# A change to a kernel

A Trainium2 kernel in raw Bass. Each change is traced through the code before it is run; then its result is given, and at the end why.

## The inputs

From the reference program:

~~~python
kernel_name = 'mk_cond_seq_d2_seqx_r8_58cd03'
~~~

The reference program's inputs, by name, type and shape:

~~~text
x: float32 [2, 512, 128]
cond_1024: float32 [2, 128]
L0_cond_ln1_g: float32 [128]
L0_cond_ln1_b: float32 [128]
L0_cond_ln2_g: float32 [128]
L0_cond_ln2_b: float32 [128]
L0_cond_ada_w: float32 [128, 768]
L0_cond_ada_b: float32 [768]
L0_cond_grid_wq: float32 [128, 128]
L0_cond_grid_wk: float32 [128, 128]
L0_cond_grid_wv: float32 [128, 128]
L0_cond_grid_wo: float32 [128, 128]
L0_cond_reg_wq: float32 [128, 128]
L0_cond_reg_wk: float32 [128, 128]
L0_cond_reg_wv: float32 [128, 128]
L0_cond_reg_wo: float32 [128, 128]
L0_cond_ent_wq: float32 [128, 128]
L0_cond_ent_wk: float32 [128, 128]
L0_cond_ent_wv: float32 [128, 128]
L0_cond_ent_wo: float32 [128, 128]
L0_cond_sem_wq: float32 [128, 128]
L0_cond_sem_wk: float32 [128, 128]
L0_cond_sem_wv: float32 [128, 128]
L0_cond_sem_wo: float32 [128, 128]
L0_cond_fus_wg: float32 [512, 4]
L0_cond_fus_bg: float32 [4]
L0_cond_fus_wo: float32 [128, 128]
L0_cond_ffn_w1: float32 [128, 512]
L0_cond_ffn_w2: float32 [512, 128]
L0_cond_ffn_w3: float32 [128, 512]
L1_cond_norm_g: float32 [128]
L1_cond_norm_b: float32 [128]
L1_cond_Wq: float32 [128, 128]
L1_cond_bq: float32 [128]
L1_cond_Wk: float32 [128, 128]
L1_cond_bk: float32 [128]
L1_cond_Wv: float32 [128, 128]
L1_cond_bv: float32 [128]
L1_cond_emb_W: float32 [128, 256]
L1_cond_emb_b: float32 [256]
L1_cond_sn_g: float32 [128]
L1_cond_sn_b: float32 [128]
L1_cond_out_W: float32 [128, 128]
L1_cond_out_b: float32 [128]
~~~

## The kernel

This version passes the check below. Parts that the changes do not touch are left out, as marked.

~~~python
from contextlib import ExitStack
import concourse.bass as bass
from concourse import mybir
F32 = mybir.dt.float32
BF16 = mybir.dt.bfloat16
ALU = mybir.AluOpType
ACT = mybir.ActivationFunctionType
AX = mybir.AxisListType
P = 128
B, S, D = 2, 512, 128
T = B * S
NT = T // P
QT = S // P
H, DH = 16, 8
G = 4
NG = H // G
F = 512
FT = F // P
SCALE = 1.0 / DH ** 0.5
TERMS = 6
DATA = TERMS * DH
MROW = 64
OUTS = 16 * 2 * 3
ROWS = MROW + 3 * G
STEPS = 2 * B * NG
VW = 32
LOOPED = STEPS // 4 - 1
C_GAIN, C_BIAS, C_NG, C_NB, C_BK, C_COND, C_ADA, C_END = 0, 3, 6, 7, 8, 9, 11, 17
A_W, A_GW, A_ID, A_HM, A_LM, A_END = 17, 17 + 768, 17 + 1024, 17 + 1152, 17 + 1280, 17 + 1304
R_G, R_BQ, R_BV, R_OB, R_COND, R_FB, R_END = 0, 256, 384, 512, 640, 896, 900
W_WO, W_FWO, W_FWG, W_W1, W_W3, W_W2, W_QV, W_K, W_OUT, W_END = (
    0, 512, 640, 656, 1168, 1680, 2192, 2448, 2576, 2704)
def program(nc, x, pk_a, pk_b, pk_c, rows, cst_bf, stk_c, stk_o, out):
    ctx = ExitStack()
    with ctx:
        def sb(name, shape, dt=F32):
            return ctx.enter_context(nc.sbuf_tensor(name, shape, dt))
        def sem(name):
            return ctx.enter_context(nc.semaphore(name))
        qk_dram = [[nc.dram_tensor(f"qk_{t}{s}", [B * NG, G, DH, TERMS, S], BF16).ap() for s in "kq"] for t in "gs"]
        v_dram = [nc.dram_tensor(f"v_{t}", [B * NG, P, QT * G * VW], F32).ap() for t in "gs"]
        x_sb = sb("x_sb", [P, NT, D])
        pa = sb("pa", [P, A_END])
        wb = sb("wb", [P, 1536])
        wc = sb("wc", [P, W_END])
# ... lines 46 to 49 left out
        nxs = sb("nxs", [P, B, S])
        v32 = sb("v32", [P, 2, B, NG, QT, G * VW])
        vb = sb("vb", [P, 4, QT, G * VW])
# ... lines 53 to 59 left out
        mprt = sb("mprt", [P, 2, QT, 3, G], BF16)
# ... lines 61 to 71 left out
        gr = sb("gr", [P, B, 2 * D])
        ls = sb("ls", [P, 5 * NT * H])
        lsm = sb("lsm", [P, 2, NT * H])
        wop = sb("wop", [P, B, 4, D + 4])
        a_buf = parts_mem[:, :, :, :, :].rearrange("p a b c d -> p (a b c d)")[:, 0:8192].bitcast(F32) \
            .rearrange("p (n g s) -> p n g s", n=2, g=G)
        kvf = kv[:, :, :, :, :].rearrange("p a b c d -> p (a b c d)")
        resid = [kvf[:, 0:1024], kvf[:, 1024:2048]]
        xh1 = kvf[:, 2048:3072].rearrange("p (t d) -> p t d", t=NT)
        v32f = v32[:, :, :, :, :, :].rearrange("p a b c d e -> p (a b c d e)")
        prod = v32f[:, 0:5120]
        o_loc = v32f[:, 5120:7168].rearrange("p (a t d) -> p a t d", a=2, t=NT)
        woT_sb = oev[:, :].rearrange("p (i c) -> p i c", i=4)
        ident = pa[:, A_ID:A_ID + P]
        hmask = pa[:, A_HM:A_HM + P]
        lmask = pa[:, A_LM:A_LM + 3 * NT]
        ident_b, diag_b = cb[:, 0:P], cb[:, P:2 * P]
        ps = ctx.enter_context(nc.psum_tensor("ps", [P, 8, 512], F32))
        LOCAL_BANKS = (2, 4, 5, 6)
        def bank(i):
            return ps[:, i, :]
        names = """x_in pa_in wb_in wo_in wc_in rw_in cst_in grid0_out sem0_out grid1_out sem1_out v_out out_done
          dve_chain act_chain gp_chain tanh_c siluT silb_ready ada_mm gr_mm ga_ready gr_ready var1 rstd1 xh1_ready xT1
          nx_ready nxs_ready pads qk_mm part1 resid1 part2 part3 tok_mm tok_act ones_set
          primed s_ready s_max split_step m_split mt_ready mt_evac st_ready st_free a_free o_evac ot_ready o_norm o_rec
          loc_scores loc_soft loc_exp loc_sum loc_norm loc_out
          woT woT_sb fold_mm fold_sb oT oT_sb p_mm logits gate_exp x1_done
          var2 rstd2 xh2_ready xT2 nx2 h_mm h_tanh h_v u_ready y_mm x2_done
          var3 rstd3 xh3_ready xT3 nx3 qv_mm k_mm q_max qv_ready q_exp q_ready k_max k_exp kt_mm kt_sb ctx_mm ctx_sb qT qT_sb
          yl_mm var4 rstd4 xh4_ready xT4 h4 h4_tanh u4 z_mm o_ready gb_ready""".split()
        sm = {n: sem(n) for n in names}
        load_done = [sem(f"load_done{u}") for u in range(4)]
        v_done = [sem(f"v_done{u}") for u in range(4)]
        m_done = [sem(f"m_done{u}") for u in range(4)]
        def chainer(eng, s):
            count = [0]
            def link(ins):
                count[0] += 1
                ins.then_inc(s, 1)
                eng.wait_ge(s, count[0])
            return link
# ... lines 113 to 116 left out
        def _(sp):
            sp.dma_start(x_sb[:, :, :], x.rearrange("b (t p) d -> p (b t) d", p=P)).then_inc(sm["x_in"], 16)
            sp.dma_start(pa[:, :], pk_a).then_inc(sm["pa_in"], 16)
            sp.dma_start(wb[:, :], pk_b).then_inc(sm["wb_in"], 16)
            stk_r = stk[:, :, :, :, :].rearrange("r a b c d -> r (a b c d)")
            sp.dma_start(stk_r[DATA:MROW, :], stk_c).then_inc(sm["cst_in"], 16)
            sp.dma_start(stk_r[MROW:ROWS, :], stk_o).then_inc(sm["cst_in"], 16)
            sp.dma_start(cb[:, :], cst_bf).then_inc(sm["cst_in"], 16)
            sp.dma_start(rw[:, :], rows).then_inc(sm["rw_in"], 16)
            def parts_out(ty, b):
                for side in range(2):
                    sp.wait_ge(sm["part3"], 2 * ty + side + 1)
                    dst = qk_dram[ty][side].rearrange("(b g) h d j q -> b (g h d) j q", b=B)[b]
                    for j0, n, first in ((0, 3, 0), (3, 2, 1 - side), (5, 1, 2 - 2 * side)):
                        own = n if side else 1
                        src = parts_mem[:, 2 * ty + side, first:first + own, b, :]
                        sp.dma_start(dst[:, j0:j0 + n, :], src if side else src.broadcast_to([P, n, S])) \
                            .then_inc(qk_out[ty][b], 16)
            def v_to_dram():
                sp.wait_ge(sm["tok_act"], 3 * NT)
                sp.wait_ge(sm["ones_set"], 1)
                for ty in range(2):
                    for bb in range(B):
                        dst = v_dram[ty].rearrange("(b g) p c -> b p g c", b=B)[bb]
                        src = v32[:, ty, bb].rearrange("p g k c -> p g (k c)")
                        sp.dma_start(dst, src).then_inc(sm["v_out"], 16)
            def load_v(u, bg):
                sp.dma_start(vb[:, u, :, :].rearrange("p k c -> p (k c)"),
                             v_dram[u % 2][bass.ds(bg, 1)].rearrange("o p c -> (o p) c")).then_inc(v_done[u], 16)
            def load(u, bg):
                for side in range(2):
                    src = qk_dram[u % 2][side].rearrange("n h d j q -> n (d j) h q")
                    sp.dma_start(stk[0:DATA, u, side, :, :], src[bass.ds(bg, 1)].rearrange("o r h q -> (o r) h q")) \
                        .then_inc(load_done[u], 16)
                sp.dma_start(stk[MROW:ROWS, u, 1, :, :].rearrange("r h q -> r (h q)"), stk_o[:, G * S:2 * G * S]) \
                    .then_inc(load_done[u], 16)
            def max_rows(step, u):
                sp.wait_ge(sm["mt_evac"], step + 1)
                sp.dma_start(stk[MROW:ROWS, u, 1, :, :],
                             mrow[:, u % 2, :].unsqueeze(1).broadcast_to([3 * G, G, S])).then_inc(m_done[u], 16)
            for ty in range(2):
                parts_out(ty, 0)
# ... lines 159 to 161 left out
            v_to_dram()
            sp.dma_start(wc[:, 0:W_W1], pk_c[:, 0:W_W1]).then_inc(sm["wo_in"], 16)
            for u in range(2, 4):
                load(u, 1)
# ... lines 166 to 171 left out
            for b in range(2):
                sp.wait_ge(qk_out[b][1], OUTS)
            sp.dma_start(wc[:, W_W1:W_END], pk_c[:, W_W1:W_END]).then_inc(sm["wc_in"], 16)
            def steps(it, last):
                for u in range(4):
                    n = 4 * it + u
                    if not (last and u == 3):
                        max_rows(n + 1, (u + 1) % 4)
                    if not last:
                        sp.wait_ge(sm["a_free"], 2 + 4 * (n + 1))
                        load(u, 2 * (it + 1) + u // 2)
                        load_v(u, 2 * (it + 1) + u // 2)
# ... lines 184 to 192 left out
        def _(gp):
# ... lines 194 to 198 left out
            def inv_std(k, eps, t0, t1, var, ready):
                gp.wait_ge(*var)
                link(gp.tensor_scalar(rstd[:, k, t0:t1], mv[:, k, t0:t1, 1], eps, None, ALU.add))
                gp.tensor_tensor(rstd[:, k, t0:t1], rstd[:, k, t0:t1], mhalf[:, t0:t1], ALU.pow).then_inc(ready, 1)
            inv_std(0, 1e-6, 0, NT, (sm["var1"], 1), sm["rstd1"])
            gp.wait_ge(sm["nx_ready"], 2)
            for par in range(2):
                gp.tensor_copy(nxs[:, :, par::2], nxb[:, :, 1 - par::2]).then_inc(sm["nxs_ready"], 1)
            gp.wait_ge(sm["tok_act"], 6 * NT)
            gp.wait_ge(sm["v_out"], 16 * 2 * B)
            pv = prod.rearrange("p (n t d) -> p n t d", n=5, t=NT)
# ... lines 210 to 214 left out
            link(gp.tensor_tensor(pg[:, :, 0:2], pg[:, :, 0:2], pg[:, :, 2:4], ALU.add))
            gp.tensor_tensor(ls[:, :].unsqueeze(2), pg[:, :, 0:1], pg[:, :, 1:2], ALU.add).then_inc(sm["loc_scores"], 1)
            gp.wait_ge(sm["loc_norm"], 1)
            for n in range(5):
# ... lines 219 to 252 left out
        gbs = ql[:, 1].rearrange("p t d -> p (t d)")
        def max_evac(act, step, par):
            act.wait_ge(sm["mt_ready"], step + 1)
            act.activation(mrow[:, par, :], bank(7)[0:3 * G, 0:S // 2].bitcast(BF16), ACT.Copy).then_inc(sm["mt_evac"], 1)
        def gate_exp(act, t):
            act.wait_ge(sm["logits"], t + 1)
            act.activation(gate[:, t, 4:8], gate[:, t, 0:4], ACT.Exp, bias=gate[:, t, 8:9],
                           accum_out=gate[:, t, 9:10]).then_inc(sm["gate_exp"], 1)
        @block.scalar
        def _(act):
            link = chainer(act, sm["act_chain"])
            act.sem_inc(sm["st_free"], 2)
# ... lines 265 to 272 left out
            for n in range(4):
                act.wait_ge(sm["qk_mm"], n + 1)
                src = ps[:, 4 + 2 * (n % 2):6 + 2 * (n % 2), :]
                act.activation(parts_mem[:, n, 0], src, ACT.Copy, scale=SCALE if n % 2 else 1.0).then_inc(sm["part1"], 1)
                act.wait_ge(sm["resid1"], n + 1)
                act.activation(parts_mem[:, n, 1], resid[n % 2].rearrange("p (b s) -> p b s", b=B), ACT.Copy) \
                    .then_inc(sm["part2"], 1)
            act.wait_ge(sm["ones_set"], 1)
            for t in range(NT):
                act.wait_ge(sm["tok_mm"], t + 1)
                bk = bank(4 + t % 4)
                act.activation(ql[:, :, t, :], bk[:, 0:256].rearrange("p (a d) -> p a d", a=2), ACT.Copy, scale=SCALE) \
                    .then_inc(sm["tok_act"], 1)
                for ty in range(2):
                    dst = v32[:, ty, t // QT, :, t % QT, :].rearrange("p g (h c) -> p g h c", h=G)[:, :, :, 0:DH]
                    src = bk[:, 256 + P * ty:384 + P * ty].rearrange("p (g h c) -> p g h c", g=NG, h=G)
                    act.activation(dst, src, ACT.Copy).then_inc(sm["tok_act"], 1)
            act.wait_ge(sm["part3"], 4)
            for j in range(3 * NT):
                act.wait_ge(sm["tok_mm"], NT + j + 1)
                src = bank(LOCAL_BANKS[j % 4])
                if j % 3 < 2:
                    dst = kv[:, 1 - j % 3:4 - j % 3:2, :, j // 3, :]
                    act.activation(dst, src.rearrange("p (n a d) -> p n a d", n=2, a=2), ACT.Copy).then_inc(sm["tok_act"], 1)
                else:
                    act.activation(kv[:, 4, :, j // 3, :], src[:, 0:256].rearrange("p (a d) -> p a d", a=2), ACT.Copy) \
                        .then_inc(sm["tok_act"], 1)
                if j == 3 * NT // 2 - 1:
                    max_evac(act, 0, 0)
            act.wait_ge(sm["woT"], 1)
            act.activation(woT_sb, bank(7).rearrange("p (i c) -> p i c", i=4), ACT.Copy).then_inc(sm["woT_sb"], 1)
            def o_evac(n):
                act.wait_ge(sm["a_free"], 4 * n + 2)
                act.wait_ge(sm["ot_ready"], n + 1)
                act.activation(oev[:, :], bank(6), ACT.Copy).then_inc(sm["o_evac"], 1)
            def steps(it, last):
                for u in range(4):
                    n = 4 * it + u
                    for kt in range(QT):
                        act.wait_ge(sm["a_free"], 4 * n + kt + 1)
                        for p in range(2):
                            act.wait_ge(sm["st_ready"], 8 * n + 2 * kt + p + 1)
                            act.activation(a_buf[:, kt % 2, 2 * p:2 * p + 2, :], ps[:, 2 + 2 * p:4 + 2 * p, :], ACT.Exp) \
                                .then_inc(sm["st_free"], 1)
                            if kt == 0 and p == 0:
                                o_evac(n)
                            if kt == 2 and p == 0 and not (last and u == 3):
                                max_evac(act, n + 1, (u + 1) % 2)
                        if last and u == 0 and kt == 0:
                            act.wait_ge(sm["loc_soft"], 1)
                            act.activation(ls[:, :], ls[:, :], ACT.Exp).then_inc(sm["loc_exp"], 1)
            act.wait_ge(sm["grid1_out"], OUTS)
            act.wait_ge(sm["sem1_out"], OUTS)
            act.wait_ge(sm["primed"], 1)
            with act.Fori(0, LOOPED) as it:
                steps(it, False)
            steps(LOOPED, True)
            o_evac(STEPS)
            act.wait_ge(sm["loc_out"], 1)
            for t in range(NT):
# ... lines 333 to 362 left out
            for b in range(B):
                act.wait_ge(sm["qT"], b + 1)
                act.activation(qT_sb[:, b, :], bank(2 + b), ACT.Copy).then_inc(sm["qT_sb"], 1)
            for b in range(B):
                act.wait_ge(sm["xT4"], b + 1)
# ... lines 368 to 372 left out
        def _(dve):
            link = chainer(dve, sm["dve_chain"])
            def stats(k, t, src):
                link(dve.bn_stats(bst[:, t, :], src))
                return dve.bn_aggr(mv[:, k, t, :], bst[:, t, :])
            def normalise(k, t, dst, src):
                return dve.tensor_scalar(dst, src, mv[:, k, t, 0:1], rstd[:, k, t:t + 1], ALU.subtract, ALU.mult)
            dve.wait_ge(sm["x_in"], 16)
# ... lines 381 to 387 left out
            link(dve.scalar_tensor_tensor(sil[:, 1, :], sil[:, 0, :], 1.0, pa[:, C_COND:C_COND + B], ALU.add, ALU.mult))
            dve.tensor_scalar(sil[:, 2, :], sil[:, 1, :], 0.5, None, ALU.mult).then_inc(sm["siluT"], 1)
            dve.wait_ge(sm["siluT"], 1)
            dve.tensor_copy(silb[:, :, :], sil[:, 2, :].unsqueeze(2).broadcast_to([P, B, P])).then_inc(sm["silb_ready"], 1)
            dve.wait_ge(sm["var1"], 1)
            dve.wait_ge(sm["rstd1"], 1)
# ... lines 394 to 404 left out
            for n in range(4):
                src = ps[:, 4 + 2 * (n % 2):6 + 2 * (n % 2), :]
                r = resid[n % 2].rearrange("p (b s) -> p b s", b=B)
                dve.wait_ge(sm["part1"], n + 1)
                dve.scalar_tensor_tensor(r, src, SCALE if n % 2 else 1.0, parts_mem[:, n, 0], ALU.mult, ALU.subtract) \
                    .then_inc(sm["resid1"], 1)
                dve.wait_ge(sm["resid1"], n + 1)
                dve.wait_ge(sm["part2"], n + 1)
                dve.tensor_tensor(parts_mem[:, n, 2], r, parts_mem[:, n, 1], ALU.subtract).then_inc(sm["part3"], 1)
            dve.wait_ge(sm["gr_mm"], 1)
            dve.wait_ge(sm["rw_in"], 16)
            link(dve.tensor_tensor(gr[:, :, :], bank(3).rearrange("p (b c) -> p b c", b=B),
                                   rw[:, R_G:R_G + 256].unsqueeze(1).broadcast_to([P, B, 256]), ALU.add))
            dve.tensor_scalar(gr[:, :, D:2 * D], gr[:, :, D:2 * D], 0.5, None, ALU.mult).then_inc(sm["gr_ready"], 1)
            def row_max(step, r, par):
                dve.wait_ge(sm["s_ready"], 16 * step + r + 1)
                dve.tensor_reduce(mneg[:, par, r:r + 1], bank(r % 2), AX.X, ALU.max, negate=True) \
                    .then_inc(sm["s_max"], 1)
            def split(step, par, again):
                m = mneg[:, par, :].rearrange("p (h q) -> p q h", h=G)
                r = mres[:, par, :].rearrange("p (h q) -> p q h", h=G)
                dve.wait_ge(sm["s_max"], 16 * (step + 1))
                if again:
                    dve.wait_ge(sm["mt_ready"], step - 1)
                dve.tensor_copy(mprt[:, par, :, 0, :], m).then_inc(sm["split_step"], 1)
                dve.wait_ge(sm["split_step"], 4 * step + 1)
                dve.tensor_tensor(r, m, mprt[:, par, :, 0, :], ALU.subtract).then_inc(sm["split_step"], 1)
                dve.wait_ge(sm["split_step"], 4 * step + 2)
                dve.tensor_copy(mprt[:, par, :, 1, :], r).then_inc(sm["split_step"], 1)
                dve.wait_ge(sm["split_step"], 4 * step + 3)
                dve.tensor_tensor(r, r, mprt[:, par, :, 1, :], ALU.subtract).then_inc(sm["split_step"], 1)
                dve.wait_ge(sm["split_step"], 4 * step + 4)
                dve.tensor_copy(mprt[:, par, :, 2, :], r).then_inc(sm["m_split"], 1)
            def o_norm(n, ty, slot):
                t7 = bank(7).rearrange("p (n c) -> p n c", c=VW)
                t4d = bank(7).rearrange("p (q h c) -> p q h c", q=QT, c=VW)
                dve.wait_ge(sm["ot_ready"], n + 2)
                dve.reciprocal(orec[:, :].unsqueeze(2), t7[:, :, DH:DH + 1]).then_inc(sm["o_rec"], 1)
                dve.wait_ge(sm["o_rec"], n + 1)
                dst = o_sb[:, ty, :, bass.ds(slot, 1), :].rearrange("p q o (h d) -> p q (o h) d", d=DH)
                inv = orec[:, :].rearrange("p (q h) -> p q h", q=QT).unsqueeze(3).broadcast_to([P, QT, G, DH])
                dve.tensor_tensor(dst, t4d[:, :, :, 0:DH], inv, ALU.mult).then_inc(sm["o_norm"], 1)
            for step in range(2):
                for r in range(4 * G):
                    row_max(step, r, step)
                split(step, step, False)
            dve.wait_ge(sm["tok_act"], 6 * NT)
            dve.memset(bank(6), 1.0).then_inc(sm["primed"], 1)
            dve.wait_ge(sm["fold_mm"], 1)
            for i in range(4):
                src = ps[:, 2 + i // 2, 256 * (i % 2):256 * (i % 2) + D + 4]
                for b in range(B):
                    dve.tensor_tensor(wop[:, b, i, 0:D], src[:, 0:D], gr[:, b, 0:D], ALU.mult)
                    ins = dve.tensor_copy(wop[:, b, i, D:D + 4], src[:, D:D + 4])
            ins.then_inc(sm["fold_sb"], 1)
            def steps(it, last):
                for u in range(4):
                    n = 4 * it + u
                    ahead = not (last and u >= 2)
                    for kt in range(QT):
                        for r in range(4 * kt, 4 * kt + 4):
                            if ahead:
                                row_max(n + 2, r, u % 2)
                            if r == 2:
                                o_norm(n, (u + 1) % 2, 2 * it + (u + 1) // 2)
                    if ahead:
                        split(n + 2, u % 2, True)
            with dve.Fori(0, LOOPED) as it:
                steps(it, False)
            dve.wait_ge(sm["loc_scores"], 1)
            lr = ls[:, 0:3 * NT * H].rearrange("p (n h) -> p n h", h=H)
            link(dve.tensor_tensor(lr, lr, lmask.unsqueeze(2).broadcast_to([P, 3 * NT, H]), ALU.add))
            l5 = ls[:, :].rearrange("p (n c) -> p n c", n=5)
            link(dve.tensor_tensor(lsm[:, :, :], l5[:, 0:4:3, :], l5[:, 1:5:3, :], ALU.max))
            link(dve.tensor_tensor(lsm[:, 0, :], lsm[:, 0, :], l5[:, 2, :], ALU.max))
            dve.tensor_tensor(l5[:, 0:3, :], l5[:, 0:3, :], lsm[:, 0:1, :].broadcast_to([P, 3, NT * H]), ALU.subtract)
            dve.tensor_tensor(l5[:, 3:5, :], l5[:, 3:5, :], lsm[:, 1:2, :].broadcast_to([P, 2, NT * H]), ALU.subtract) \
                .then_inc(sm["loc_soft"], 1)
            dve.wait_ge(sm["loc_exp"], 1)
            link(dve.tensor_tensor(lsm[:, :, :], l5[:, 0:4:3, :], l5[:, 1:5:3, :], ALU.add))
            link(dve.tensor_tensor(lsm[:, 0, :], lsm[:, 0, :], l5[:, 2, :], ALU.add))
            link(dve.reciprocal(lsm[:, :, :], lsm[:, :, :]))
            dve.tensor_tensor(l5[:, 0:3, :], l5[:, 0:3, :], lsm[:, 0:1, :].broadcast_to([P, 3, NT * H]), ALU.mult)
            dve.tensor_tensor(l5[:, 3:5, :], l5[:, 3:5, :], lsm[:, 1:2, :].broadcast_to([P, 2, NT * H]), ALU.mult) \
                .then_inc(sm["loc_norm"], 1)
            steps(LOOPED, True)
            o_norm(STEPS, 1, B * NG)
            def p_out(t):
                a = 2 * (t % 3)
                return ps[:, a:a + 2, :].rearrange("p n (i c) -> p (n i) c", i=2)
            for t in range(NT + 1):
                if t < NT:
                    g = gate[:, t, :]
                    dve.wait_ge(sm["p_mm"], t + 1)
                    link(dve.tensor_reduce(g[:, 0:4], p_out(t)[:, :, D:132].rearrange("p i c -> p c i"), AX.X, ALU.add))
                    link(dve.tensor_tensor(g[:, 0:4], g[:, 0:4], rw[:, R_FB:R_FB + 4], ALU.add))
                    dve.tensor_reduce(g[:, 8:9], g[:, 0:4], AX.X, ALU.max, negate=True).then_inc(sm["logits"], 1)
                if t >= 1:
                    k = t - 1
# ... lines 504 to 555 left out
            for b in range(B):
# ... lines 557 to 559 left out
                link(dve.tensor_tensor(k[:, 1:2], k[:, 0:1], pa[:, C_BK:C_BK + 1], ALU.add))
                dve.tensor_tensor(k[:, 2:3], pa[:, C_BK:C_BK + 1], k[:, 1:2], ALU.subtract).then_inc(sm["k_max"], 1)
                dve.wait_ge(sm["qv_mm"], b + 1)
                qv = ps[:, 2 + 2 * b:4 + 2 * b, :].rearrange("p n (t c) -> p (n t) c", t=2)
# ... lines 564 to 612 left out
        def ffn_out(pe, b):
            pe.wait_ge(sm["u_ready"], FT * (b + 1))
            for t in range(QT):
                for f in range(FT):
                    ins = pe.matmul(bank(6 + b)[:, P * t:P * (t + 1)], u_sb[:, f, b, P * t:P * (t + 1)],
                                    wc[:, W_W2 + P * f:W_W2 + P * (f + 1)], start=f == 0, stop=f == FT - 1)
            ins.then_inc(sm["y_mm"], 1)
        @block.tensor
        def _(pe):
            pe.sem_inc(sm["ot_ready"], 1)
            pe.sem_inc(sm["a_free"], 2)
# ... lines 624 to 632 left out
            ins.then_inc(sm["gr_mm"], 1)
            def transposes(bk, src, dst, ready, base):
                for t in range(QT):
                    pe.wait_ge(ready, base + t + 1)
                    ins = pe.transpose(bank(bk)[:, P * t:P * (t + 1)], src[:, base + t, :], ident)
                ins.then_inc(dst, 1)
            for b in range(B):
                transposes(b, xh1, sm["xT1"], sm["xh1_ready"], QT * b)
            pe.wait_ge(sm["wb_in"], 16)
            pe.wait_ge(sm["nx_ready"], 2)
            for n in range(4):
                if n >= 2:
                    pe.wait_ge(sm["resid1"], n - 1)
                for b in range(B):
                    ins = pe.matmul(bank(4 + 2 * (n % 2) + b), wb[:, P * n:P * (n + 1)], nxb[:, b, :],
                                    start=True, stop=True)
                ins.then_inc(sm["qk_mm"], 1)
            def tokens(t, shift):
                b, q = t // QT, t % QT
                return nxp[:, b, 1 + shift + P * q:1 + shift + P * (q + 1)]
            for t in range(NT):
                if t < 4:
                    pe.wait_ge(sm["resid1"], 3 + t // 2)
                else:
                    pe.wait_ge(sm["tok_act"], 3 * (t - 3))
                pe.matmul(bank(4 + t % 4), tokens(t, 0), wb[:, 512:1024], start=True, stop=True).then_inc(sm["tok_mm"], 1)
            def local_products(t):
                b, q = t // QT, t % QT
                for k in range(3):
                    j = 3 * t + k
                    pe.wait_ge(sm["tok_act"], 3 * NT + max(j - 3, 0))
                    dst = bank(LOCAL_BANKS[j % 4])
                    if k == 0:
                        ins = pe.matmul(dst, tokens(t, 0), wb[:, 1024:1536], start=True, stop=True)
                    elif k == 1:
                        pe.matmul(dst[:, 0:256], tokens(t, -1), wb[:, 1024:1280], start=True, stop=True)
                        ins = pe.matmul(dst[:, 256:512], tokens(t, 1), wb[:, 1024:1280], start=True, stop=True)
                    else:
                        ins = pe.matmul(dst[:, 0:256], nxs[:, b, P * q:P * (q + 1)], wb[:, 1280:1536], start=True, stop=True)
                    ins.then_inc(sm["tok_mm"], 1)
            def score(u, r, step):
                h, q = r // QT, r % QT
                dst = bank(r % 2)
                if step is not None:
                    pe.wait_ge(sm["s_max"], 16 * step + r - 1)
                ins = pe.matmul(dst, stk[:, u, 1, h, P * q:P * (q + 1)], stk[:, u, 0, h, :], start=True, stop=u % 2 == 1)
                if u % 2 == 0:
                    ins = pe.matmul(dst[:, P * q:P * (q + 1)], ident_b, diag_b, start=False, stop=True)
                ins.then_inc(sm["s_ready"], 1)
            def score_t(u, kt, h, step):
                if h % 2 == 0:
                    pe.wait_ge(sm["st_free"], 8 * step + 2 * kt + h // 2 + 1)
                dst = bank(2 + h)
                ins = pe.matmul(dst, stk[:, u, 0, h, P * kt:P * (kt + 1)], stk[:, u, 1, h, :], start=True, stop=u % 2 == 1)
                if u % 2 == 0:
                    ins = pe.matmul(dst[:, P * kt:P * (kt + 1)], ident_b, diag_b, start=False, stop=True)
                if h % 2 == 1:
                    ins.then_inc(sm["st_ready"], 1)
            def weighted(u, kt, step):
                pe.wait_ge(sm["st_free"], 2 + 8 * step + 2 * kt + 2)
                if kt == 0:
                    pe.wait_ge(sm["o_evac"], step + 1)
                for h in range(G):
                    ins = pe.matmul(bank(6)[VW * h:VW * (h + 1), :], vb[:, u, kt, VW * h:VW * (h + 1)],
                                    a_buf[:, kt % 2, h, :], start=kt == 0, stop=kt == QT - 1)
                ins.then_inc(sm["a_free"], 1)
            def o_back(n):
                pe.wait_ge(sm["mt_evac"], n + 1)
                pe.wait_ge(sm["o_evac"], n + 1)
                for q in range(QT):
                    ins = pe.transpose(bank(7)[:, P * q:P * (q + 1)], oev[:, P * q:P * (q + 1)], ident)
                ins.then_inc(sm["ot_ready"], 1)
            def max_t(step, par, normed):
                pe.wait_ge(sm["m_split"], step + 1)
                if normed is not None:
                    pe.wait_ge(sm["o_norm"], normed)
                for q in range(QT):
                    ins = pe.transpose(bank(7)[0:3 * G, P // 2 * q:P // 2 * (q + 1)].bitcast(BF16),
                                       mprt[:, par, q].rearrange("p c h -> p (c h)"), ident_b)
                ins.then_inc(sm["mt_ready"], 1)
            pe.wait_ge(sm["cst_in"], 48)
            pe.wait_ge(sm["nxs_ready"], 2)
            pe.wait_ge(sm["gr_ready"], 1)
            for step in range(2):
                pe.wait_ge(load_done[step], 48)
                for r in range(4 * G):
                    score(step, r, step if 16 * step + r >= 2 else None)
                    if r % QT == QT - 1:
                        local_products(G * step + r // QT)
                if step == 0:
                    max_t(0, 0, None)
            pe.wait_ge(sm["wo_in"], 16)
            pe.wait_ge(sm["mt_evac"], 1)
            for i in range(4):
                ins = pe.transpose(bank(7)[:, P * i:P * (i + 1)], wc[:, W_WO + P * i:W_WO + P * (i + 1)], ident)
            ins.then_inc(sm["woT"], 1)
            pe.wait_ge(sm["woT_sb"], 1)
            for i in range(4):
                dst = ps[:, 2 + i // 2, 256 * (i % 2):256 * (i % 2) + D + 4]
                pe.matmul(dst[:, 0:D], woT_sb[:, i, :], wc[:, W_FWO:W_FWO + D], start=True, stop=True)
                ins = pe.matmul(dst[:, D:D + 4], woT_sb[:, i, :], wc[:, W_FWG + 4 * i:W_FWG + 4 * (i + 1)],
                                start=True, stop=True)
            ins.then_inc(sm["fold_mm"], 1)
            pe.wait_ge(m_done[0], 16)
            pe.wait_ge(sm["fold_sb"], 1)
            for h in range(G):
                score_t(0, 0, h, 0)
            def steps(it, last):
                for u in range(4):
                    n = 4 * it + u
                    ahead = not (last and u >= 2)
                    w = (u + 2) % 4
                    for kt in range(QT):
                        if kt == 0 and ahead:
                            pe.wait_ge(load_done[w], 48 * (it + 1 + (u >= 2)))
                        more = not (last and u == 3 and kt == 3)
                        if kt == 3 and more:
                            pe.wait_ge(m_done[(u + 1) % 4], 16 * (it + 1 + (u == 3)))
                        def st(h):
                            if more and kt < 3:
                                score_t(u, kt + 1, h, n)
                            elif more:
                                score_t((u + 1) % 4, 0, h, n + 1)
                        def s(i):
                            if ahead:
                                score(w, 4 * kt + i, n + 2)
                        s(0)
                        st(0)
                        s(1)
                        st(1)
                        if kt == 0:
                            pe.wait_ge(v_done[u], 16 * (it + 1))
                        weighted(u, kt, n)
                        if kt == 0:
                            o_back(n)
                        if kt == 1 and not (last and u == 3):
                            max_t(n + 1, (u + 1) % 2, n + 1)
                        s(2)
                        st(2)
                        st(3)
                        s(3)
            with pe.Fori(0, LOOPED) as it:
                steps(it, False)
            steps(LOOPED, True)
            pe.wait_ge(sm["o_norm"], STEPS)
            pe.wait_ge(sm["o_evac"], STEPS + 1)
            for q in range(QT):
                ins = pe.transpose(bank(7)[:, P * q:P * (q + 1)], oev[:, P * q:P * (q + 1)], ident)
            ins.then_inc(sm["ot_ready"], 1)
            def out_t(t):
                b, q = t // QT, t % QT
                if t == 1:
                    pe.wait_ge(sm["o_norm"], STEPS + 1)
                if t >= 2:
                    pe.wait_ge(sm["oT_sb"], t - 1)
                def tile(ty):
                    first = b * NG + 1
                    return o_sb[:, ty, q, first:first + NG, :].rearrange("p g c -> p (g c)")
# ... lines 791 to 793 left out
                ins.then_inc(sm["oT"], 1)
            pe.wait_ge(sm["o_norm"], STEPS + 1)
            pe.wait_ge(sm["loc_out"], 1)
            out_t(0)
            pe.wait_ge(sm["fold_sb"], 1)
            for t in range(NT):
                if t + 1 < NT:
# ... lines 801 to 812 left out
            for b in range(B):
                pe.wait_ge(sm["nx2"], B)
                for f in range(FT):
# ... lines 816 to 819 left out
                    pe.matmul(bank(2 * (n % 3) + 1), wc[:, W_W3 + P * f:W_W3 + P * (f + 1)], nT[:, b, :],
                              start=True, stop=True).then_inc(sm["h_mm"], 1)
                    if b == 1 and f == 2:
                        ffn_out(pe, 0)
# ... lines 824 to 827 left out
            for b in range(B):
                pe.wait_ge(sm["nx3"], b + 1)
                pe.matmul(bank(6 + b), wc[:, W_K:W_K + D], nT[:, b, :], start=True, stop=True).then_inc(sm["k_mm"], 1)
                for t in range(QT):
                    ins = pe.matmul(ps[:, 2 + 2 * b + t // 2, 256 * (t % 2):256 * (t % 2 + 1)], nT[:, b, P * t:P * (t + 1)],
# ... lines 833 to 899 left out
    return (np.eye(P, dtype=np.float32), hmask, lmask.reshape(P, 3 * NT), cst_bf.astype(bf),
            stk_c.reshape(MROW - DATA, -1).astype(bf), stk_o.reshape(3 * G, -1).astype(bf))
def kernel(**inputs):
# ... lines 903 to 909 left out
    def block(w, j):
        return w[..., P * j:P * (j + 1)]
# ... lines 912 to 930 left out
    args = [nc.dram_tensor(k, v.shape, mybir.dt.from_np(v.dtype), kind="ExternalInput").ap() for k, v in arrays.items()]
    args.append(nc.dram_tensor("out", (B, S, D), F32, kind="ExternalOutput").ap())
# ... lines 933 to 936 left out
~~~

## The check

Each version is built for the chip and then run in the instruction-level simulator with its race detector on. The run must end, and the outputs must be finite and agree with the reference within bounds. A version can fail by a data race, a semaphore race, a deadlock, NaN or inf, wrong values, a read of memory that it has not written, or a refusal by the build. The simulator fills memory that was never written with NaN and refuses most reads of bytes that still belong to an earlier tile. The race detector takes semaphore waits and drains, with what follows from them, as order. Queue order serves between TensorE's matmuls and transposes, except in the row-tile case below; on another engine it does not order a compute instruction's write after an earlier compute instruction's read, whatever the distance. It also counts as data races, when nothing orders them, two engines on one PSUM bank and 32-partition quadrant, reads included; two matmuls from different row tiles of one tiling mode into one bank and quadrant; and two Pool instructions in which different Q7 cores both read or both write the same 16 partitions, the cores being counted from each operand's start partition. A wait on an engine's compute instruction covers its earlier compute instructions. Most reads of SBUF or PSUM bytes last written under another tensor's name are refused, padding included.

## Change 1, to the kernel above

~~~diff
--- before.py
+++ after.py
@@ -87,7 +87,6 @@
         lmask = pa[:, A_LM:A_LM + 3 * NT]
         ident_b, diag_b = cb[:, 0:P], cb[:, P:2 * P]
         ps = ctx.enter_context(nc.psum_tensor("ps", [P, 8, 512], F32))
-        LOCAL_BANKS = (2, 4, 5, 6)
         def bank(i):
             return ps[:, i, :]
         names = """x_in pa_in wb_in wo_in wc_in rw_in cst_in grid0_out sem0_out grid1_out sem1_out v_out out_done
@@ -290,17 +289,18 @@
             act.wait_ge(sm["part3"], 4)
             for j in range(3 * NT):
                 act.wait_ge(sm["tok_mm"], NT + j + 1)
-                src = bank(LOCAL_BANKS[j % 4])
+                src = bank(2 + j % 4)
                 if j % 3 < 2:
                     dst = kv[:, 1 - j % 3:4 - j % 3:2, :, j // 3, :]
                     act.activation(dst, src.rearrange("p (n a d) -> p n a d", n=2, a=2), ACT.Copy).then_inc(sm["tok_act"], 1)
                 else:
                     act.activation(kv[:, 4, :, j // 3, :], src[:, 0:256].rearrange("p (a d) -> p a d", a=2), ACT.Copy) \
                         .then_inc(sm["tok_act"], 1)
-                if j == 3 * NT // 2 - 1:
+                if j == 14:
+                    act.wait_ge(sm["woT"], 1)
+                    act.activation(woT_sb, bank(7).rearrange("p (i c) -> p i c", i=4), ACT.Copy).then_inc(sm["woT_sb"], 1)
+                if j == 17:
                     max_evac(act, 0, 0)
-            act.wait_ge(sm["woT"], 1)
-            act.activation(woT_sb, bank(7).rearrange("p (i c) -> p i c", i=4), ACT.Copy).then_inc(sm["woT_sb"], 1)
             def o_evac(n):
                 act.wait_ge(sm["a_free"], 4 * n + 2)
                 act.wait_ge(sm["ot_ready"], n + 1)
@@ -314,7 +314,7 @@
                             act.wait_ge(sm["st_ready"], 8 * n + 2 * kt + p + 1)
                             act.activation(a_buf[:, kt % 2, 2 * p:2 * p + 2, :], ps[:, 2 + 2 * p:4 + 2 * p, :], ACT.Exp) \
                                 .then_inc(sm["st_free"], 1)
-                            if kt == 0 and p == 0:
+                            if kt == 0 and p == 1:
                                 o_evac(n)
                             if kt == 2 and p == 0 and not (last and u == 3):
                                 max_evac(act, n + 1, (u + 1) % 2)
@@ -420,43 +420,52 @@
                 dve.wait_ge(sm["s_ready"], 16 * step + r + 1)
                 dve.tensor_reduce(mneg[:, par, r:r + 1], bank(r % 2), AX.X, ALU.max, negate=True) \
                     .then_inc(sm["s_max"], 1)
-            def split(step, par, again):
+            def split(step, par, k):
                 m = mneg[:, par, :].rearrange("p (h q) -> p q h", h=G)
                 r = mres[:, par, :].rearrange("p (h q) -> p q h", h=G)
-                dve.wait_ge(sm["s_max"], 16 * (step + 1))
-                if again:
-                    dve.wait_ge(sm["mt_ready"], step - 1)
-                dve.tensor_copy(mprt[:, par, :, 0, :], m).then_inc(sm["split_step"], 1)
-                dve.wait_ge(sm["split_step"], 4 * step + 1)
-                dve.tensor_tensor(r, m, mprt[:, par, :, 0, :], ALU.subtract).then_inc(sm["split_step"], 1)
-                dve.wait_ge(sm["split_step"], 4 * step + 2)
-                dve.tensor_copy(mprt[:, par, :, 1, :], r).then_inc(sm["split_step"], 1)
-                dve.wait_ge(sm["split_step"], 4 * step + 3)
-                dve.tensor_tensor(r, r, mprt[:, par, :, 1, :], ALU.subtract).then_inc(sm["split_step"], 1)
-                dve.wait_ge(sm["split_step"], 4 * step + 4)
-                dve.tensor_copy(mprt[:, par, :, 2, :], r).then_inc(sm["m_split"], 1)
-            def o_norm(n, ty, slot):
+                if k == 0:
+                    dve.wait_ge(sm["s_max"], 16 * (step + 1))
+                else:
+                    dve.wait_ge(sm["split_step"], 4 * step + k)
+                if k == 0:
+                    dve.tensor_copy(mprt[:, par, :, 0, :], m).then_inc(sm["split_step"], 1)
+                elif k == 1:
+                    dve.tensor_tensor(r, m, mprt[:, par, :, 0, :], ALU.subtract).then_inc(sm["split_step"], 1)
+                elif k == 2:
+                    dve.tensor_copy(mprt[:, par, :, 1, :], r).then_inc(sm["split_step"], 1)
+                elif k == 3:
+                    dve.tensor_tensor(r, r, mprt[:, par, :, 1, :], ALU.subtract).then_inc(sm["split_step"], 1)
+                else:
+                    dve.tensor_copy(mprt[:, par, :, 2, :], r).then_inc(sm["m_split"], 1)
+            def o_inv(n):
                 t7 = bank(7).rearrange("p (n c) -> p n c", c=VW)
-                t4d = bank(7).rearrange("p (q h c) -> p q h c", q=QT, c=VW)
                 dve.wait_ge(sm["ot_ready"], n + 2)
                 dve.reciprocal(orec[:, :].unsqueeze(2), t7[:, :, DH:DH + 1]).then_inc(sm["o_rec"], 1)
+            def o_norm(n, ty, slot):
+                t4d = bank(7).rearrange("p (q h c) -> p q h c", q=QT, c=VW)
                 dve.wait_ge(sm["o_rec"], n + 1)
                 dst = o_sb[:, ty, :, bass.ds(slot, 1), :].rearrange("p q o (h d) -> p q (o h) d", d=DH)
                 inv = orec[:, :].rearrange("p (q h) -> p q h", q=QT).unsqueeze(3).broadcast_to([P, QT, G, DH])
                 dve.tensor_tensor(dst, t4d[:, :, :, 0:DH], inv, ALU.mult).then_inc(sm["o_norm"], 1)
+            def fold():
+                dve.wait_ge(sm["fold_mm"], 1)
+                for i, n, bk in ((0, 3, 6), (3, 1, 7)):
+                    src = bank(bk)[:, 0:n * (D + 4)].rearrange("p (i c) -> p i c", i=n)
+                    for b in range(B):
+                        dve.tensor_tensor(wop[:, b, i:i + n, 0:D], src[:, :, 0:D],
+                                          gr[:, b:b + 1, 0:D].broadcast_to([P, n, D]), ALU.mult)
+                    ins = dve.tensor_copy(wop[:, :, i:i + n, D:D + 4],
+                                          src[:, :, D:D + 4].unsqueeze(1).broadcast_to([P, B, n, 4]))
+                ins.then_inc(sm["fold_sb"], 1)
+                dve.wait_ge(sm["fold_sb"], 1)
+                dve.memset(bank(6), 1.0).then_inc(sm["primed"], 1)
             for step in range(2):
                 for r in range(4 * G):
                     row_max(step, r, step)
-                split(step, step, False)
-            dve.wait_ge(sm["tok_act"], 6 * NT)
-            dve.memset(bank(6), 1.0).then_inc(sm["primed"], 1)
-            dve.wait_ge(sm["fold_mm"], 1)
-            for i in range(4):
-                src = ps[:, 2 + i // 2, 256 * (i % 2):256 * (i % 2) + D + 4]
-                for b in range(B):
-                    dve.tensor_tensor(wop[:, b, i, 0:D], src[:, 0:D], gr[:, b, 0:D], ALU.mult)
-                    ins = dve.tensor_copy(wop[:, b, i, D:D + 4], src[:, D:D + 4])
-            ins.then_inc(sm["fold_sb"], 1)
+                    if step == 1 and r < 5:
+                        split(0, 0, r)
+                    if step == 1 and r == 7:
+                        fold()
             def steps(it, last):
                 for u in range(4):
                     n = 4 * it + u
@@ -465,10 +474,12 @@
                         for r in range(4 * kt, 4 * kt + 4):
                             if ahead:
                                 row_max(n + 2, r, u % 2)
-                            if r == 2:
+                            if r < 5 and not (last and u == 3):
+                                split(n + 1, (u + 1) % 2, r)
+                            if r == 4:
+                                o_inv(n)
+                            if r == 5:
                                 o_norm(n, (u + 1) % 2, 2 * it + (u + 1) // 2)
-                    if ahead:
-                        split(n + 2, u % 2, True)
             with dve.Fori(0, LOOPED) as it:
                 steps(it, False)
             dve.wait_ge(sm["loc_scores"], 1)
@@ -488,6 +499,7 @@
             dve.tensor_tensor(l5[:, 3:5, :], l5[:, 3:5, :], lsm[:, 1:2, :].broadcast_to([P, 2, NT * H]), ALU.mult) \
                 .then_inc(sm["loc_norm"], 1)
             steps(LOOPED, True)
+            o_inv(STEPS)
             o_norm(STEPS, 1, B * NG)
             def p_out(t):
                 a = 2 * (t % 3)
@@ -656,20 +668,32 @@
                 else:
                     pe.wait_ge(sm["tok_act"], 3 * (t - 3))
                 pe.matmul(bank(4 + t % 4), tokens(t, 0), wb[:, 512:1024], start=True, stop=True).then_inc(sm["tok_mm"], 1)
-            def local_products(t):
+            def local_product(j):
+                t, k = j // 3, j % 3
                 b, q = t // QT, t % QT
-                for k in range(3):
-                    j = 3 * t + k
-                    pe.wait_ge(sm["tok_act"], 3 * NT + max(j - 3, 0))
-                    dst = bank(LOCAL_BANKS[j % 4])
-                    if k == 0:
-                        ins = pe.matmul(dst, tokens(t, 0), wb[:, 1024:1536], start=True, stop=True)
-                    elif k == 1:
-                        pe.matmul(dst[:, 0:256], tokens(t, -1), wb[:, 1024:1280], start=True, stop=True)
-                        ins = pe.matmul(dst[:, 256:512], tokens(t, 1), wb[:, 1024:1280], start=True, stop=True)
-                    else:
-                        ins = pe.matmul(dst[:, 0:256], nxs[:, b, P * q:P * (q + 1)], wb[:, 1280:1536], start=True, stop=True)
-                    ins.then_inc(sm["tok_mm"], 1)
+                pe.wait_ge(sm["tok_act"], 3 * NT + max(j - 3, 0))
+                dst = bank(2 + j % 4)
+                if k == 0:
+                    ins = pe.matmul(dst, tokens(t, 0), wb[:, 1024:1536], start=True, stop=True)
+                elif k == 1:
+                    pe.matmul(dst[:, 0:256], tokens(t, -1), wb[:, 1024:1280], start=True, stop=True)
+                    ins = pe.matmul(dst[:, 256:512], tokens(t, 1), wb[:, 1024:1280], start=True, stop=True)
+                else:
+                    ins = pe.matmul(dst[:, 0:256], nxs[:, b, P * q:P * (q + 1)], wb[:, 1280:1536], start=True, stop=True)
+                ins.then_inc(sm["tok_mm"], 1)
+            def wo_transposes():
+                pe.wait_ge(sm["wo_in"], 16)
+                for i in range(4):
+                    ins = pe.transpose(bank(7)[:, P * i:P * (i + 1)], wc[:, W_WO + P * i:W_WO + P * (i + 1)], ident)
+                ins.then_inc(sm["woT"], 1)
+            def fold():
+                pe.wait_ge(sm["woT_sb"], 1)
+                for i in range(4):
+                    dst = bank(6 + i // 3)[:, (D + 4) * (i % 3):(D + 4) * (i % 3 + 1)]
+                    pe.matmul(dst[:, 0:D], woT_sb[:, i, :], wc[:, W_FWO:W_FWO + D], start=True, stop=True)
+                    ins = pe.matmul(dst[:, D:D + 4], woT_sb[:, i, :], wc[:, W_FWG + 4 * i:W_FWG + 4 * (i + 1)],
+                                    start=True, stop=True)
+                ins.then_inc(sm["fold_mm"], 1)
             def score(u, r, step):
                 h, q = r // QT, r % QT
                 dst = bank(r % 2)
@@ -688,14 +712,17 @@
                     ins = pe.matmul(dst[:, P * kt:P * (kt + 1)], ident_b, diag_b, start=False, stop=True)
                 if h % 2 == 1:
                     ins.then_inc(sm["st_ready"], 1)
-            def weighted(u, kt, step):
-                pe.wait_ge(sm["st_free"], 2 + 8 * step + 2 * kt + 2)
-                if kt == 0:
-                    pe.wait_ge(sm["o_evac"], step + 1)
+            def weighted(u, kt, step, half):
+                if half == 0:
+                    pe.wait_ge(sm["st_free"], 2 + 8 * step + 2 * kt + 2)
+                    if kt == 0:
+                        pe.wait_ge(sm["o_evac"], step + 1)
+                q = slice(S // 2 * half, S // 2 * (half + 1))
                 for h in range(G):
-                    ins = pe.matmul(bank(6)[VW * h:VW * (h + 1), :], vb[:, u, kt, VW * h:VW * (h + 1)],
-                                    a_buf[:, kt % 2, h, :], start=kt == 0, stop=kt == QT - 1)
-                ins.then_inc(sm["a_free"], 1)
+                    ins = pe.matmul(bank(6)[VW * h:VW * (h + 1), q], vb[:, u, kt, VW * h:VW * (h + 1)],
+                                    a_buf[:, kt % 2, h, q], start=kt == 0 and half == 0, stop=kt == QT - 1 and half == 1)
+                if half == 1:
+                    ins.then_inc(sm["a_free"], 1)
             def o_back(n):
                 pe.wait_ge(sm["mt_evac"], n + 1)
                 pe.wait_ge(sm["o_evac"], n + 1)
@@ -717,24 +744,17 @@
                 pe.wait_ge(load_done[step], 48)
                 for r in range(4 * G):
                     score(step, r, step if 16 * step + r >= 2 else None)
-                    if r % QT == QT - 1:
-                        local_products(G * step + r // QT)
-                if step == 0:
-                    max_t(0, 0, None)
-            pe.wait_ge(sm["wo_in"], 16)
-            pe.wait_ge(sm["mt_evac"], 1)
-            for i in range(4):
-                ins = pe.transpose(bank(7)[:, P * i:P * (i + 1)], wc[:, W_WO + P * i:W_WO + P * (i + 1)], ident)
-            ins.then_inc(sm["woT"], 1)
-            pe.wait_ge(sm["woT_sb"], 1)
-            for i in range(4):
-                dst = ps[:, 2 + i // 2, 256 * (i % 2):256 * (i % 2) + D + 4]
-                pe.matmul(dst[:, 0:D], woT_sb[:, i, :], wc[:, W_FWO:W_FWO + D], start=True, stop=True)
-                ins = pe.matmul(dst[:, D:D + 4], woT_sb[:, i, :], wc[:, W_FWG + 4 * i:W_FWG + 4 * (i + 1)],
-                                start=True, stop=True)
-            ins.then_inc(sm["fold_mm"], 1)
+                    if r % 4 < 3:
+                        local_product(12 * step + 3 * (r // 4) + r % 4)
+                    if step == 1 and r == 2:
+                        wo_transposes()
+                    if step == 1 and r == 5:
+                        fold()
+                    if step == 1 and r == 8:
+                        pe.wait_ge(sm["fold_sb"], 1)
+                        max_t(0, 0, None)
             pe.wait_ge(m_done[0], 16)
-            pe.wait_ge(sm["fold_sb"], 1)
+            pe.wait_ge(sm["tok_act"], 6 * NT)
             for h in range(G):
                 score_t(0, 0, h, 0)
             def steps(it, last):
@@ -758,19 +778,20 @@
                                 score(w, 4 * kt + i, n + 2)
                         s(0)
                         st(0)
+                        st(1)
                         s(1)
-                        st(1)
                         if kt == 0:
                             pe.wait_ge(v_done[u], 16 * (it + 1))
-                        weighted(u, kt, n)
-                        if kt == 0:
-                            o_back(n)
+                        weighted(u, kt, n, 0)
                         if kt == 1 and not (last and u == 3):
                             max_t(n + 1, (u + 1) % 2, n + 1)
                         s(2)
                         st(2)
                         st(3)
                         s(3)
+                        weighted(u, kt, n, 1)
+                        if kt == 0:
+                            o_back(n)
             with pe.Fori(0, LOOPED) as it:
                 steps(it, False)
             steps(LOOPED, True)
~~~

### Trace

1. Hunks in order.
 - `LOCAL_BANKS` (2,4,5,6) is removed.
 - Scalar local loop: reads bank `2 + j % 4`; woT evacuation after j=14; `max_evac(0)` after j=17 (was 11).
 - Scalar steps: `o_evac(n)` moves from p=0 to p=1 of kt=0.
 - Vector: `split` is cut into five parts k=0..4, its wait on `mt_ready` is gone; `o_norm` is divided into `o_inv` and `o_norm`; `fold` reads banks 6, 7 and then sets bank 6 to 1.0.
 - Vector steps: split of step n+1 runs during step n at r=0..4, `o_inv` at r=4, `o_norm` at r=5.
 - Tensor: one `local_product` after each score with r%4 < 3; `wo_transposes`, `fold` to banks 6 and 7; `weighted` in two column halves; `max_t(0)` after r=8 of step 1; `o_back` at the end of kt=0.

2. Local products: j = 12·step + 3·(r//4) + r%4 gives 0..11 and 12..23, each once. Write of j waits `tok_act` ≥ 24+max(j−3,0). Bank reuse is j−4, whose read makes tok_act 24+j−3. It matches. Banks 2..5; the earlier token phase used 4..7, all evacuated at tok_act 24. Banks 2 and 3 before: bank 3 was gr, read before `gr_ready`, which TensorE awaits. Bank 2's earlier user is in left-out lines; the old code also wrote bank 2 here.

3. Does the setup order deadlock? TensorE step 1: r=0 gives j=12, r=1 j=13, r=2 j=14, then `wo_transposes`, which waits `wo_in`. ScalarE after j=14 waits `woT`: tok_mm for 14 precedes it. r=4,5 give j=15,16; j=16 needs tok_act 24+13, i.e. j=12 evacuated: done before the woT wait. j=15 needs j=11. Then `fold` waits `woT_sb`, supplied after j=14. Good. r=6 gives j=17.
 Score at r needs `s_max` ≥ 16+r−1, i.e. row maxima up to r−2. DVE step 1 r=7 runs row_max 7 then fold, waiting `fold_mm`, issued after TensorE r=5. TensorE r=8 score needs s_max 23, i.e. row 6; it does not wait on fold. Then TensorE waits `fold_sb` and runs `max_t(0)`, m_split ≥ 1 from split part 4 at r=4. ScalarE then `max_evac(0)` after j=17, needing mt_ready 1. TensorE's products before max_t: r=8 gives j=18, needing tok_act 24+15: j=14 evacuated. No cycle.
 `wo_in` is sent by the sync engine after `v_to_dram`, which needs tok_act 24 and ones_set; lines between are left out (159 to 161), probably loads 0 and 1. Nothing printed there waits for max_evac: in old code `max_t(0)` came before the wo_in wait, and `m_done[0]` for step 0 sits at lines 166 to 171 after the load of wo_in. Closed on the printed lines.

4. Bank 7 in setup: token t=3,7 evacuated; wo transposes written at step 1, r=2, with tok_act waits above 24. woT evac reads bank 7 before `woT_sb`; TensorE fold writes bank 7 (i=3) after it. DVE reads both banks before `fold_sb`; max_t follows `fold_sb`. max_evac reads then; the next bank 7 write is `o_back(0)`, which waits mt_evac 1. Bank 6: fold's three matmuls occupy 3·132=396 fp32 ≤ 512; bank 6 last read at token t=6, tok_act 24. The memset of bank 6 waits `fold_sb` 1. Then o_evac(0) reads bank 6: `primed` is awaited by ScalarE before the loop. Closed.
 Are start flags safe? Each fold matmul has start=True over disjoint columns, no accumulation follows, so cleared bits do no harm.

5. Fold shapes: `bank(6)[:,0:396]` as [P,3,132]; dst `wop[:, b, 0:3, 0:128]` [P,3,128]; gr `[:, b:b+1, 0:D]` broadcast to [P,3,128]. The copy: dst [P,2,3,4], src unsqueeze(1) broadcast [P,2,3,4]. Legal, one PSUM tensor input. `gr` is written by DVE earlier and TensorE waits gr_ready before scores, whose s_ready DVE waits on: ordered. i=3: n=1 from bank 7, 0:132, matching i//3=1, i%3=0.
 Is `oev` (woT_sb) safe? Fold matmuls read oev; o_evac(0) writes oev after primed, from fold_mm. Closed.

6. score_t(0,0) writes banks 2..5 after tok_act 48: all of j=23 evacuated. Its `st_free` wait 1 and 2 come from the two preset increments. ScalarE writes tok_act to 48 before entering steps. `fold_sb` was already awaited at r=8. Closed.

7. Split waits. Initially split(0) parts at step 1 r=0..4: part 0 waits s_max 16, part k waits split_step 4·0+k; parts 0..3 add four. Split(1): in step n=0, r=0..4, waits s_max 32. Before it, `row_max(2, 0, 0)` is called, which waits s_ready 33, then s_max 32 holds (33 possible, still ≥). Part k waits 4+k. Split(n+1) last is n=30 → step 31 (STEPS=2·2·4·... NG=4, so 16). STEPS=16, LOOPED=3; last u=3 is n=15, split skipped; n=14 does split 15. Good.
 At k=0, s_max has rows of step n+2 mixed: each increment on DVE is in order, so s_max ≥ 16(n+2) covers row 15 of step n+1. In program order DVE row 15 precedes. Met.

8. mneg and mprt reuse. During step n, `row_max(n+2, r, u%2)` writes mneg par u%2; split(n+1) reads par (u+1)%2. Next, in step n+1, row_max(n+3, 0) writes mneg par (u+1)%2. Reads by split(n+1) parts 0 and 1: is there an order for write-after-read on DVE? Part 2 waits split_step ≥ 4(n+1)+2, which covers parts 0 and 1. Closed.
 mres: part 4 reads r of par; part 1 of split(n+3) rewrites it two steps later; part 4 increments m_split, max_t waits it, and DVE later waits ot_ready after max_t. Between, s_ready waits from later TensorE scores follow.
 mprt: max_t(n+1) reads mprt par (u+1)%2; rewritten by split(n+3) part 0 in step n+2. The removed wait was mt_ready ≥ step−1. Now DVE at step n+2, r=0 waits s_ready ≥ 16(n+4)+1, from score(n+4, 0) issued after max_t(n+1) on TensorE (kt=1 of step n). A wait covers earlier ones. But when `ahead` is false: n=14, split(15), no row_max. mprt par 1 was read by max_t(13) at step 12; DVE waited in step 13 on s_ready for step 15. Closed. Likewise split(2) against max_t(0): step 1 row_max(3,0) waits a score after max_t(0). Closed.

9. Does max_t(n+1) at kt=1 of step n deadlock against DVE? It needs m_split n+2 (part 4 at DVE r=4) and `o_norm` ≥ n+1 (r=5). DVE r=4: row_max(n+2,4) waits score r=4, TensorE kt=1, s(0), before max_t. r=5 row_max waits score r=5: s(1), also before `weighted` half 0 and max_t. Score 5 needs s_max of row 3. `o_inv(n)` waits ot_ready n+2: preset 1 plus o_back(0..n) gives n+2, at the end of kt=0. Good. kt=0's s(3) (r=3) precedes o_back.

10. o_back(n) at kt=0's end waits mt_evac n+1 and o_evac n+1. ScalarE o_evac(n) at kt=0,p=1 waits a_free ≥ 4n+2 and ot_ready n+1. weighted(0, half 0) waits o_evac n+1 and st_free 2+8n+2. At p=1 Exp is issued after st_ready 8n+2. The initial four score_t supply st_ready 1 and 2 for step 0. Next, st(2) for kt=1 needs st_free 8n+2+1+1=8n+4, met by both Exps of kt=0. st(0) for kt=1 needs 8n+3: first Exp. Good; no wait on o_evac before those.

11. a_free counts: preset 2; weighted half 1 of step m, kt adds one: after step n−1, a_free = 2+4n. o_evac(n) requires 4n+2: all weighted of step n−1, including half 1 at the end of kt=3. Closed. Exp for kt waits a_free 4n+kt+1: minus preset 2, completed 4n+kt−1 weighted, so kt−2's is done, protecting `a_buf[kt%2]`. But can it proceed: ScalarE's Exp of kt+1 needs 4n+kt+2, weighted kt−1 complete, issued at the end of kt−1. TensorE within kt after st(0) and st(1) needs st_free of kt, in `weighted` half 0. For st(2) in iteration kt → kt+1, needs Exp kt p=0,1: 8n+2(kt+1)+1+1, with preset 2 this means Exps through kt p=1. Those need a_free 4n+kt+1, weighted kt−2. Closed.

12. Accumulation in halves. weighted half 0 kt=0 `start=True` on the bank's quadrant h, columns 0..255, clears bits of the whole 2 KiB × quadrant. Half 1 kt=0 has `start` False: bits clear in columns 256..511, so it overwrites. The Trainium skill on PSUM says exactly this for bits cleared by the first matmul. Between halves nothing else writes bank 6. Later kt accumulate. Does the simulator object to `stop` only in half 1, or a group with start False on those columns? The skill permits this idiom ("later groups' first matmuls find their bits clear and overwrite"). Half 0 at kt=3 lacks stop, half 1 has it; on the chip `last_mm` has no effect. Likely closed.
 Bank 6 quadrants: output partition VW·h, one 32-row quadrant each, K=128, so no row tile conflict.

13. Bank 7 conflicts in steps. o_back(n) writes bank 7 after mt_evac n+1 (max_evac(n) read, kt=2 of step n−1). DVE o_inv/o_norm read it; max_t(n+1) writes after o_norm n+1. ScalarE max_evac(n+1) at kt=2,p=0 waits mt_ready n+2. Bank 7 is clean. The last step: final transposes wait o_norm 16, o_evac 17; `o_inv(16)` waits ot_ready 18: 1+16+1. mt_evac 16 was awaited at o_back(15). Closed.
 orec: o_inv(n+1) rewrites what o_norm(n) read. Order: DVE o_inv(n+1) waits ot_ready n+3, o_back(n+1) after max_t(n+1), which waited o_norm n+1. For n=15: final transposes wait o_norm 16. Closed.
 oev: o_evac(n) waits ot_ready n+1, i.e. o_back(n−1). Closed.

14. sync engine: `load(u)` for step n+4 waits a_free 2+4(n+1): all weighted of n including half 1; vb safe, and score_t of step n precedes. `max_rows(n+1)` waits mt_evac n+2, and writes stk row for u+1; scores of that buffer (`score(w,..)`, w=(u+1)%4, step n+1) were done in step n−1, before. For step 0's row, `max_rows(0)` follows mt_evac 1, which now comes while step 1 scores run; stk u=0 scores of step 0 precede max_t(0) on TensorE. Closed.
 m_done wait at kt=3 of step n before `st`: max_evac(n+1) at kt=2,p=0 on ScalarE needs st_ready 8n+5: scores st(0),st(1) for kt=2, issued at kt=1. Closed.

15. Bank 0/1 score order: score waits s_max 16·step + r−1. s(1) moved after st(1): order of r unchanged. DVE row r waits at r=0 nothing blocking beyond split's own waits; split(n+1) at r=0 needs s_max already met. For last u=2 (n=14) without ahead, o_inv at r=4 waits o_back(14), fine, and m_split comes first.
 DVE between loop and tail: `loc_scores` depends on Pool after tok_act 48, v_out; ScalarE loc_exp at last u=0 kt=0 after kt=0's Exps waits loc_soft; its o_evac(12) came earlier. TensorE meanwhile waits s_max of step 14; the TensorE work behind `loc_exp` was issued by the end of step 11. No cycle. Local product's Pool inputs (kv, ql) are untouched, though the `prod` region overlay on v32 keeps its v_out wait.

16. Residual: kv overlays resid and xh1; local evacuation still waits `part3` 4. wo_transposes read wc after wo_in. Out-of-view lines 793 and the primed value 1.0 are unchanged in use; o_norm(0) normalises primed ones into slot (u+1)//2=0, finite. The riskiest new access is split part 0 rewriting mprt with the mt_ready wait dropped; `row_max`'s s_ready wait closes it, and the half-bank accumulation is closed by the cleared bits. The forecast is a pass, with slight doubt over left-out lines.

Verdict before the run: it passes the check (chance of passing: 84 in 100).

### Result

The version passed the check.

## Why change 1 passed

A near version deadlocked:

~~~text
DeadlockException: Deadlock detected!
simulate(): machine quiescent with 37 timeline(s) still parked — deadlock:
  core 0 I-118: parked on SemWait { wait: SyncWait { sync_type: semaphore, id: 144, ant_name: Some("mt_evac"), wait_mode: sem_ge_imm, wait_value: Some(1), wait_reg: None }, receive_overhead_ns: 0 }
  core 0 I-2011: parked on SemWait { wait: SyncWait { sync_type: semaphore, id: 142, ant_name: Some("m_split"), wait_mode: sem_ge_imm, wait_value: Some(1), wait_reg: None }, receive_overhead_ns: 29 }
[cut]
~~~

From that version to this one (the hunks that bear on the fault; 4 others are left out):

~~~diff
--- before.py
+++ after.py
@@ -298,8 +297,9 @@
                     act.activation(kv[:, 4, :, j // 3, :], src[:, 0:256].rearrange("p (a d) -> p a d", a=2), ACT.Copy) \
                         .then_inc(sm["tok_act"], 1)
-                if j == 3 * NT // 2 - 1:
+                if j == 14:
+                    act.wait_ge(sm["woT"], 1)
+                    act.activation(woT_sb, bank(7).rearrange("p (i c) -> p i c", i=4), ACT.Copy).then_inc(sm["woT_sb"], 1)
+                if j == 17:
                     max_evac(act, 0, 0)
-            act.wait_ge(sm["woT"], 1)
-            act.activation(woT_sb, bank(7).rearrange("p (i c) -> p i c", i=4), ACT.Copy).then_inc(sm["woT_sb"], 1)
             def o_evac(n):
                 act.wait_ge(sm["a_free"], 4 * n + 2)
@@ -453,13 +465,6 @@
                     if step == 1 and r < 5:
                         split(0, 0, r)
-            dve.wait_ge(sm["tok_act"], 6 * NT)
-            dve.memset(bank(6), 1.0).then_inc(sm["primed"], 1)
-            dve.wait_ge(sm["fold_mm"], 1)
-            for i in range(4):
-                src = ps[:, 2 + i // 2, 256 * (i % 2):256 * (i % 2) + D + 4]
-                for b in range(B):
-                    dve.tensor_tensor(wop[:, b, i, 0:D], src[:, 0:D], gr[:, b, 0:D], ALU.mult)
-                    ins = dve.tensor_copy(wop[:, b, i, D:D + 4], src[:, D:D + 4])
-            ins.then_inc(sm["fold_sb"], 1)
+                    if step == 1 and r == 7:
+                        fold()
             def steps(it, last):
                 for u in range(4):
@@ -728,22 +745,15 @@
                 for r in range(4 * G):
                     score(step, r, step if 16 * step + r >= 2 else None)
-                    if r % QT == QT - 1:
-                        local_products(G * step + r // QT)
-                if step == 0:
-                    max_t(0, 0, None)
-            pe.wait_ge(sm["wo_in"], 16)
-            pe.wait_ge(sm["mt_evac"], 1)
-            for i in range(4):
-                ins = pe.transpose(bank(7)[:, P * i:P * (i + 1)], wc[:, W_WO + P * i:W_WO + P * (i + 1)], ident)
-            ins.then_inc(sm["woT"], 1)
-            pe.wait_ge(sm["woT_sb"], 1)
-            for i in range(4):
-                dst = ps[:, 2 + i // 2, 256 * (i % 2):256 * (i % 2) + D + 4]
-                pe.matmul(dst[:, 0:D], woT_sb[:, i, :], wc[:, W_FWO:W_FWO + D], start=True, stop=True)
-                ins = pe.matmul(dst[:, D:D + 4], woT_sb[:, i, :], wc[:, W_FWG + 4 * i:W_FWG + 4 * (i + 1)],
-                                start=True, stop=True)
-            ins.then_inc(sm["fold_mm"], 1)
+                    if r % 4 < 3:
+                        local_product(12 * step + 3 * (r // 4) + r % 4)
+                    if step == 1 and r == 2:
+                        wo_transposes()
+                    if step == 1 and r == 5:
+                        fold()
+                    if step == 1 and r == 8:
+                        pe.wait_ge(sm["fold_sb"], 1)
+                        max_t(0, 0, None)
             pe.wait_ge(m_done[0], 16)
-            pe.wait_ge(sm["fold_sb"], 1)
+            pe.wait_ge(sm["tok_act"], 6 * NT)
             for h in range(G):
                 score_t(0, 0, h, 0)
~~~

The place most easily broken is where TensorE issues `max_t(0, 0, None)`. It waits for `m_split` 1, which only split part 4 of step 0 raises. Those parts now run on VectorE inside `if step == 1 and r < 5`, each after a `row_max` of step 1. Part 4 comes after `row_max(1, 4, 1)`, which waits for `s_ready` 21, the fifth score of step 1.

The near version kept `if step == 0:` / `max_t(0, 0, None)`, ahead of every step 1 score. Its split was already delayed, as the unchanged `if step == 1 and r < 5:` shows. TensorE therefore waited for `m_split` while VectorE needed `s_ready` 17 even for part 0. The message prints a wait for `m_split` 1, which is `max_t(0)`. The wait for `mt_evac` 1 is likely `max_rows(0)` downstream. VectorE's park is cut from the message, so that half is read from the code.

In this version `if step == 1 and r == 8:` places `max_t` after score 8, so part 4 can finish first. ScalarE's `max_evac` moved with it, to `if j == 17`. Left after j=11 it would wait for `mt_ready` while `local_product(16)`, which TensorE issues ahead of `max_t`, waits for j=12 to be evacuated (not run). The deciding rule comes from the code: a wait must not precede, on its queue, work that its increment depends on.

On a chip. No chip run of this version is shown, and a pass in the simulator leaves that open.

The trace in hindsight. The forecast was right. Step 3 decided it: `max_t(0)` needs "m_split ≥ 1 from split part 4 at r=4", and the scores that part needs come first.

False counts: step 4, "fold's three matmuls", is six, two for each of three `i` in bank 6; the 396 columns are right. Step 7, "last is n=30 → step 31", is n=14 and step 15, as that step then says. Step 10's "no wait on o_evac before those" holds for `st(0)` but not for `st(2)`: `weighted(u, kt, n, 0)` stands before `st(2)` and at kt=0 waits for `o_evac`. No hang follows, since `o_evac(n)` comes after the Exps of kt=0, whose scores were issued earlier, and its own waits, `a_free` 4n+2 and `ot_ready` n+1, are met by what TensorE issued earlier.

Step 3 rested on left-out lines with "probably loads 0 and 1", and again in the place it gives `m_done[0]`. The pass settles for the simulator that these left-out lines cause no hang here. Step 16 named the dropped `mt_ready` wait as the riskiest place, while the near version failed at the placement closed in step 3.

To carry over. When a producer's work is delayed into a later step's loop, check that the consumer's wait on the other queue stands after the scores which that delayed work itself waits for, and move the evacuation that follows it too.
